# A change to a kernel

A Trainium2 kernel in Tile. Each change is traced through the code before it is run; then its result is given, and at the end why.

## The inputs

From the reference program:

~~~python
kernel_name = 'mk_conv_attn_hybrid_d4_conv_nchw256_e68af1'
~~~

The reference program's inputs, by name, type and shape:

~~~text
x: float32 [4, 256, 32, 32]
L0_conv_norm_g: float32 [256]
L0_conv_norm_b: float32 [256]
L0_conv_in_w: float32 [772, 256]
L0_conv_conv_w: float32 [512, 4]
L0_conv_conv_b: float32 [512]
L0_conv_dt_bias: float32 [4]
L0_conv_A_log: float32 [4]
L0_conv_Dp: float32 [4]
L0_conv_rms_w: float32 [256]
L0_conv_out_w: float32 [256, 256]
L0_conv_se1_w: float32 [64, 256]
L0_conv_se1_b: float32 [64]
L0_conv_se2_w: float32 [256, 64]
L0_conv_se2_b: float32 [256]
L1_conv_g_w: float32 [1, 256]
L1_conv_g_b: float32 [1]
L1_conv_theta_w: float32 [1, 256]
L1_conv_theta_b: float32 [1]
L1_conv_phi_w: float32 [1, 256]
L1_conv_phi_b: float32 [1]
L1_conv_w_w: float32 [256, 1]
L1_conv_w_b: float32 [256]
L1_conv_bn_gamma: float32 [256]
L1_conv_bn_beta: float32 [256]
L2_attn_Wq: float32 [256, 256]
L2_attn_bq: float32 [256]
L2_attn_Wk: float32 [256, 256]
L2_attn_bk: float32 [256]
L2_attn_Wv: float32 [256, 256]
L2_attn_bv: float32 [256]
L2_ffn_Wg: float32 [256, 8]
L2_ffn_bg: float32 [8]
L2_ffn_W1: float32 [8, 256, 1024]
L2_ffn_b1: float32 [8, 1024]
L2_ffn_W2: float32 [8, 1024, 256]
L2_ffn_b2: float32 [8, 256]
L3_attn_W_qk: float32 [2, 256, 256]
L3_attn_b_qk: float32 [2, 256]
L3_attn_W_v: float32 [256, 256]
L3_attn_b_v: float32 [256]
L3_attn_gamma: float32 [256]
L3_attn_beta: float32 [256]
L3_ffn_U_i: float32 [256, 256]
L3_ffn_V_i: float32 [256, 256]
L3_ffn_b_i: float32 [256]
L3_ffn_U_f: float32 [256, 256]
L3_ffn_V_f: float32 [256, 256]
L3_ffn_b_f: float32 [256]
L3_ffn_U_c: float32 [256, 256]
L3_ffn_V_c: float32 [256, 256]
L3_ffn_b_c: float32 [256]
L3_ffn_U_o: float32 [256, 256]
L3_ffn_V_o: float32 [256, 256]
L3_ffn_b_o: float32 [256]
~~~

## The kernel

This version passes the check below. Parts that the changes do not touch are left out, as marked.

~~~python
from contextlib import ExitStack
from types import SimpleNamespace
import concourse.bass as bass
import concourse.tile as tile
from concourse import mybir
from concourse._compat import with_exitstack
from concourse.masks import make_identity, make_lower_triangular, make_upper_triangular
F32 = mybir.dt.float32
BF16 = mybir.dt.bfloat16
I32 = mybir.dt.int32
AF = mybir.ActivationFunctionType
ALU = mybir.AluOpType
AX = mybir.AxisListType
PSUM = bass.MemoryType.PSUM
DRAM = bass.MemoryType.DRAM
P = 128
B = 4
L = 1024
T = B * L
D = 256
C = D // P
W = 512
NBLK = T // W
BPI = L // W
NT = T // P
TPI = L // P
TPB = W // P
EPS = 1e-5
NH = 4
HD = 64
NXBC = 4
DCONV = 4
NSE = 64
E = 8
HID = 1024
NHC = HID // P
TW = 256
SUB = TW // P
NE = NT - TPI
EARLY = (2 * NE * P - E * (TW - 1)) // TW
TILES = (2 * T + E * (TW - 1)) // TW - EARLY
FIRM = 2 * T // TW + E // 2 - EARLY
G = 16
AWAY = 1024.0
NMOE = C * HID + NHC * D + NHC + D
NG = 3
NJ = 4
SG = 8
COLS = {
# ... lines 50 to 53 left out
ROWS = {
# ... lines 55 to 57 left out
NCOL = sum(COLS.values())
NROW = sum(ROWS.values())
IN_ORDER = {
    mybir.EngineType.PE, mybir.EngineType.DVE, mybir.EngineType.Activation, mybir.EngineType.Pool
}
NW = {"w_l0": 260 + 512 + 256 + 64, "w_l2": 768 + 8, "w_l3": 768, "w_u": 768, "w_v": 768}
ZDT = D + NH
def _bc(ap, axis, n):
    a = ap.unsqueeze(axis)
    shape = list(a.shape)
    shape[axis] = n
    return a.to_broadcast(shape)
def _setup(s):
    nc = s.nc
    cols = s.const.tile([P, NCOL], F32, name="cols")
    nc.scalar.dma_start(cols, s.d["cols"])
    rows = s.const.tile([P, NROW], F32, name="rows")
    nc.scalar.dma_start(rows, s.d["rows"].to_broadcast([P, NROW]))
    s.col, s.row = {}, {}
    for held, sizes, src in ((s.col, COLS, cols), (s.row, ROWS, rows)):
        at = 0
# ... lines 79 to 81 left out
    s.ident = s.const.tile([P, P], F32, name="ident")
    make_identity(nc, s.ident)
    s.upper = s.const.tile([P, P], F32, name="upper")
    make_upper_triangular(nc, s.upper, diag=True)
    s.lower = s.const.tile([P, P], F32, name="lower")
    make_lower_triangular(nc, s.lower, diag=False)
    s.ones = s.const.tile([P, P], F32, name="ones")
    nc.vector.memset(s.ones, 1.0)
    s.rank = s.const.tile([P, E], F32, name="rank")
    for e in range(E):
        nc.vector.memset(s.rank[:, e : e + 1], float(E - e))
    s.power = s.const.tile([P, TPI], F32, name="power")
    nc.vector.memset(s.power, -0.5)
    s.xn = s.dram.tile([T + P, D + 2], F32, name="xn")
    s.xn_early = s.dram.tile([NE * P, D + 2], F32, name="xn_early")
    s.acc = s.dram.tile([T + P, D], F32, name="acc")
    zero = s.const.tile([P, D + 2], F32, name="zero")
# ... lines 99 to 101 left out
def _weights(s, name):
    w = s.wpool.tile([P, C, NW[name]], F32, name=name, tag="w")
    s.nc.scalar.dma_start(w, s.d[name].rearrange("(k p) n -> p k n", p=P))
    return w
def _moments(s, pool, src, n):
    nc = s.nc
    mv = pool.tile([P, n, 2], F32, name=f"mv{n}", bufs=3)
    for j in range(n):
        stats = pool.tile([P, nc.vector.BN_STATS_DIM], F32, name="stats", bufs=4)
        nc.vector.bn_stats(stats, src(j))
        nc.vector.bn_aggr(mv[:, j, :], stats)
    return mv
def _normalise(s, pool, dst, src, mv):
    _scaled(s, dst, src, mv, _rstd(s, pool, mv))
def _rstd(s, pool, mv):
    n = mv.shape[1]
    rstd = pool.tile([P, n], F32, name=f"rstd{n}", bufs=3)
    s.nc.gpsimd.tensor_scalar_add(rstd, mv[:, :, 1], EPS)
    s.nc.gpsimd.tensor_tensor(rstd, rstd, s.power[:, :n], ALU.pow)
    return rstd
def _scaled(s, dst, src, mv, rstd):
    for j in range(dst.shape[1]):
        s.nc.vector.tensor_scalar(
            dst[:, j, :], src[:, j, :], mv[:, j, 0:1], rstd[:, j : j + 1],
            ALU.subtract, ALU.mult,
        )
def _turn(s, p, src, k):
    for j in range(src.shape[1]):
        s.nc.tensor.transpose(p[:, j, :], src[:, j, bass.ts(k, P)], s.ident)
def _layer0_and_1(s):
    nc, tc = s.nc, s.tc
    off = DCONV - 1
    with ExitStack() as ctx:
        keep = ctx.enter_context(tc.tile_pool(name="l0_keep", bufs=1))
        w = keep.tile([P, C, NW["w_l0"]], F32, name="w_l0")
        nc.scalar.dma_start(w, s.d["w_l0"].rearrange("(k p) n -> p k n", p=P))
        se2 = keep.tile([NSE, D], F32, name="se2")
        nc.scalar.dma_start(se2, s.d["w_se2"])
        wide = keep.tile([P, 5, D], F32, name="wide")
# ... lines 141 to 143 left out
        v = SimpleNamespace(
# ... lines 145 to 147 left out
            of_x=keep.tile([P, NT, C, 3], F32, name="of_x"),
            of_y=keep.tile([P, NT, 3], F32, name="of_y"),
            xbc=[keep.tile([P, NXBC, off + L], F32, name=f"xbc{b}") for b in range(B)],
            zs=[keep.tile([P, TPI, D], F32, name=f"zs{b}") for b in range(B)],
            dtr=keep.tile([P, NT, NH], F32, name="dtr"),
            ss=keep.tile([P, NT], F32, name="ss"),
# ... lines 154 to 162 left out
        with ExitStack() as body:
            pools = SimpleNamespace(
                scan=body.enter_context(tc.tile_pool(name="ssm", bufs=2)),
                out=body.enter_context(tc.tile_pool(name="out", bufs=2)),
                ps=body.enter_context(tc.tile_pool(name="ssm_ps", bufs=2, space=PSUM)),
# ... lines 168 to 174 left out
def _project(s, v, keep):
    nc, tc = s.nc, s.tc
    off = DCONV - 1
    with ExitStack() as ctx:
        one = ctx.enter_context(tc.tile_pool(name="proj_one", bufs=1))
        pool = ctx.enter_context(tc.tile_pool(name="proj", bufs=2))
        ps = ctx.enter_context(tc.tile_pool(name="proj_ps", bufs=3, space=PSUM))
        turner = one.tile([P, C, 3 + P], F32, name="turner")
# ... lines 183 to 186 left out
        held = {}
        def load(i):
            b, t0 = divmod(i * W, L)
            x = pool.tile([P, C, W], F32, name="x", bufs=3)
            for k in range(C):
                nc.sync.dma_start(x[:, k, :], s.d["x"][b, k * P : (k + 1) * P, t0 : t0 + W])
            for j in range(TPB):
                n = i * TPB + j
                p = ps.tile([P, C, 3 + P], F32, name="p_x", bufs=2)
# ... lines 196 to 203 left out
            un = pool.tile([P, TPB, D], F32, name="un")
# ... lines 205 to 207 left out
        def turn(i):
            u = pool.tile([P, C, W], F32, name="u")
            for k in range(C):
                p = ps.tile([P, W], F32, name="p_w", bufs=4)
                _turn(s, p.rearrange("p (j t) -> p j t", t=P), held[i], k)
                nc.scalar.activation(
                    u[:, k, :], p, AF.Identity,
                    bias=s.col["norm_b"][:, k : k + 1], scale=s.col["norm_g"][:, k : k + 1],
                )
            held[i] = u
        def project(i):
            u = held.pop(i)
            b, t0 = divmod(i * W, L)
            for j in range(TPB):
                n = t0 // P + j
                p = ps.tile([P, ZDT], F32, name="p_z", bufs=2)
# ... lines 224 to 229 left out
            for m in range(NXBC):
                p = ps.tile([P, W], F32, name="p_w", bufs=4)
# ... lines 232 to 236 left out
        def convolve(b):
            for m in range(NXBC):
                x = v.xbc[b][:, m, :]
                acc = pool.tile([P, L], F32, name="acc")
# ... lines 241 to 263 left out
def _decays(s, keep, pool, ps, dtr):
    nc, tc = s.nc, s.tc
    shape = [P, NT, NH]
    dt = keep.tile(shape, F32, name="dt")
    a = keep.tile(shape, F32, name="a")
    head = keep.tile(shape, F32, name="head")
    total = keep.tile(shape, F32, name="total")
    tail = keep.tile(shape, F32, name="tail")
    e = pool.tile(shape, F32, name="e", bufs=1)
    nc.vector.scalar_tensor_tensor(e, dtr, -1.0, dtr, ALU.mult, ALU.max)
    nc.scalar.activation(e, e, AF.Exp, scale=-1.0)
    e1 = pool.tile(shape, F32, name="e1", bufs=1)
    nc.vector.tensor_scalar_add(e1, e, 1.0)
    num = pool.tile(shape, F32, name="num", bufs=1)
    nc.scalar.activation(num, e1, AF.Ln)
    none = pool.tile(shape, F32, name="none", bufs=1)
    nc.vector.tensor_single_scalar(none, e1, 1.0, ALU.is_equal)
    nc.vector.tensor_add(num, num, none)
    den = pool.tile(shape, F32, name="den", bufs=1)
# ... lines 283 to 287 left out
    na = pool.tile([P, NH], F32, name="na")
# ... lines 289 to 291 left out
    for mat, dst in ((s.upper, head), (s.ones, total), (s.lower, tail)):
        p = ps.tile([P, ZDT], F32, name="p_z", bufs=2)[:, : NT * NH]
# ... lines 294 to 297 left out
def _scan(s, v, pools, b):
    nc, pool, ps = s.nc, pools.scan, pools.ps
    (a, head), xbc, zs = v.decay, v.xbc[b], v.zs[b]
    off = DCONV - 1
    state = pool.tile([P, NH, HD], F32, name="state")
    for c in range(TPI):
# ... lines 304 to 306 left out
        ptr = ps.tile([P, 4, P], F32, name="ptr")
# ... lines 308 to 310 left out
        xb = pool.tile([P, 3, P], F32, name="xb")
        nc.scalar.copy(xb, ptr[:, :3, :])
        gm = pool.tile([P, P], F32, name="gm")
        nc.vector.tensor_mul(gm, ptr[:, 3, :], s.upper)
        xh = xb[:, :2, :].rearrange("p c (h d) -> p (c h) d", d=HD)
        au = pool.tile([P, NH, P], F32, name="au")
        for h in range(NH):
            nc.scalar.mul(au[:, h, :], s.upper, a[:, n, h : h + 1])
        pd = ps.tile([P, NH, P], F32, name="pd", bufs=1)
        nc.tensor.matmul(pd, s.lower, au, start=True, stop=True)
        m_h = pool.tile([P, NH, P], F32, name="m_h")
        nc.scalar.activation(m_h, pd, AF.Exp)
        nc.vector.tensor_mul(m_h, m_h, _bc(gm, 1, NH))
        xdt = pool.tile([P, NH, HD], F32, name="xdt")
        nc.gpsimd.tensor_mul(xdt, xh, _bc(v.dt[:, n, :], 2, HD))
        py = ps.tile([P, NH, HD], F32, name="py", bufs=1)
        for h in range(NH):
            nc.tensor.matmul(py[:, h, :], m_h[:, h, :], xdt[:, h, :], start=True, stop=True)
        y = pool.tile([P, NH, HD], F32, name="y")
        nc.gpsimd.tensor_mul(y, xh, _bc(s.row["Dp"], 2, HD))
        nc.vector.tensor_add(y, y, py)
        xw = pool.tile([P, NH, HD], F32, name="xw")
        nc.gpsimd.tensor_mul(xw, xh, _bc(v.tail[:, n, :], 2, HD))
        pst = ps.tile([P, 2, NH, HD], F32, name="pst")
        if c > 0:
            nc.tensor.matmul(pst[:, 0], cT, state, start=True, stop=True)
            y_in = pool.tile([P, NH, HD], F32, name="y_in")
# ... lines 338 to 347 left out
        sq = pool.tile([P, D], F32, name="sq")
        nc.scalar.activation(sq, zs[:, c, :], AF.Square, accum_out=v.ss[:, n : n + 1])
def _out(s, v, pools, b):
    nc, pool, ps = s.nc, pools.out, pools.ps
    def small(*shape):
        return ps.tile([P, W], F32, name="p_o")[: shape[0], : shape[1]]
    rstd = pool.tile([P, TPI], F32, name="rstd")
    nc.gpsimd.tensor_scalar(rstd, v.ss[:, bass.ts(b, TPI)], 1.0 / D, EPS, ALU.mult, ALU.add)
    nc.gpsimd.tensor_tensor(rstd, rstd, s.power, ALU.pow)
    yT = pool.tile([P, C, L], F32, name="yT", bufs=1)
    part = pool.tile([P, C, BPI], F32, name="part")
    for i in range(BPI):
        diag = pool.tile([P, TPB, P], F32, name="diag")
# ... lines 361 to 373 left out
    pooled = pool.tile([P, C], F32, name="pooled")
# ... lines 375 to 382 left out
    mean = pool.tile([P, C], F32, name="mean")
# ... lines 384 to 387 left out
    hdn = pool.tile([NSE, P], F32, name="hdn")
# ... lines 389 to 391 left out
    att = pool.tile([P, D], F32, name="att")
# ... lines 393 to 395 left out
    w = pool.tile([P, C, D + 3], F32, name="w_att")
    nc.vector.tensor_mul(w[:, :, :D], v.w_out, _bc(att, 1, C))
    for k in range(C):
        for j in range(3):
            junk = pool.tile([P, D], F32, name="junk")
# ... lines 401 to 413 left out
def _layer1(s, v):
    nc, tc = s.nc, s.tc
    with ExitStack() as ctx:
        pool = ctx.enter_context(tc.tile_pool(name="l1", bufs=1))
        ps = ctx.enter_context(tc.tile_pool(name="l1_ps", bufs=1, space=PSUM))
        def new(name, *shape):
            return pool.tile([P, *shape], F32, name=name)
# ... lines 421 to 434 left out
        dots = ps.tile([P, B], F32, name="dots")
        nc.tensor.matmul(dots, s.ones, dot, start=True, stop=True)
        y = s.l1_y = s.const.tile([P, NT], F32, name="l1_y")
# ... lines 438 to 442 left out
        def total(name, values):
            p = ps.tile([P, 1], F32, name=name)
            nc.tensor.matmul(p, s.ones, values, start=True, stop=True)
            mean = new(f"{name}_mean", 1)
            nc.vector.tensor_scalar_mul(mean, p, 1.0 / T)
            return mean
# ... lines 449 to 460 left out
        p = ps.tile([P, D], F32, name="p_row")
# ... lines 462 to 465 left out
        s.l1_row = s.const.tile([P, D], F32, name="l1_row")
        nc.vector.tensor_copy(s.l1_row, p)
def _layer2_attention(s):
# ... lines 469 to 474 left out
    mine = own.enter_context(tc.tile_pool(name="choice", bufs=2))
    one = own.enter_context(tc.tile_pool(name="choice_ps", bufs=1, space=PSUM))
    with ExitStack() as ctx:
        keep = ctx.enter_context(tc.tile_pool(name="l2_keep", bufs=1))
        pool = ctx.enter_context(tc.tile_pool(name="l2", bufs=2))
        ps = ctx.enter_context(tc.tile_pool(name="l2_ps", bufs=2, space=PSUM))
        def wide():
            return ps.tile([P, W], F32, name="p_w", bufs=3)
        def slim():
            return wide()[:, :D]
        def single():
            return one.tile([P, W], F32, name="p_one")
        m_qk = keep.tile([P, C, D], F32, name="m_qk")
        b_qk = keep.tile([P, C], F32, name="b_qk")
# ... lines 489 to 502 left out
        def front(b):
            v = SimpleNamespace(
                u=pool.tile([P, C, L], F32, name="u"), q=pool.tile([P, C, L], F32, name="q"),
                v=pool.tile([P, TPI, D], F32, name="v"),
            )
            un = {}
            def norm(i, parts=1):
                n = b * TPI + i * TPB
                un[i] = pool.tile([P, TPB, D], F32, name="un")
# ... lines 512 to 522 left out
            def turn(i):
                for k in range(C):
                    p = wide()
                    _turn(s, p.rearrange("p (j t) -> p j t", t=P), un[i], k)
                    dst = v.u[:, k, bass.ts(i, W)]
                    if k % 2:
                        nc.vector.tensor_copy(dst, p)
                    else:
                        nc.scalar.copy(dst, p)
            def query(i):
                for m in range(C):
                    p = wide()
                    for k in range(C):
                        nc.tensor.matmul(
                            p, m_qk[:, k, bass.ts(m, P)], v.u[:, k, bass.ts(i, W)],
                            start=k == 0, stop=k == C - 1,
                        )
                    nc.scalar.activation(
                        v.q[:, m, bass.ts(i, W)], p, AF.Identity, bias=b_qk[:, m : m + 1]
                    )
            def value(i):
                for n in range(i * TPB, (i + 1) * TPB):
                    p = slim()
                    for k in range(C):
                        nc.tensor.matmul(
                            p, v.u[:, k, bass.ts(n, P)], wv[:, k, :],
                            start=k == 0, stop=k == C - 1,
                        )
                    nc.vector.tensor_add(v.v[:, n, :], p, s.row["bv"])
# ... lines 552 to 556 left out
        def give(first, last, pool=mine, wide=wide):
            lg = pool.tile([P, TPB, E], F32, name="lg")
            xn = pool.tile([P, TPB, D + 2], F32, name="xn")
            xnT = pool.tile([P, C, W], F32, name="xnT", bufs=1)
            def slim():
                return wide()[:, :D]
            held = {}
            def moments(lo, hi):
                mine = s.rows[:, lo:hi, :]
                nc.sync.dma_start(s.acc[lo * P : hi * P, :].rearrange("(j p) d -> p j d", p=P), mine)
                mv = _moments(s, pool, lambda j: mine[:, j, :], hi - lo)
                held[lo] = mv, _rstd(s, pool, mv)
            def scaled(lo, hi):
                _scaled(s, xn[:, lo - first : hi - first, :D], s.rows[:, lo:hi, :], *held[lo])
            def norm(lo, hi):
                moments(lo, hi)
                scaled(lo, hi)
            def turn(lo, hi):
                for k in range(C):
                    p = wide()[:, : (hi - lo) * P]
                    _turn(
                        s, p.rearrange("p (j t) -> p j t", t=P),
                        xn[:, lo - first : hi - first, :D], k,
                    )
                    nc.scalar.copy(xnT[:, k, (lo - first) * P : (hi - first) * P], p)
            def logits(lo, hi):
                at = slice(lo - first, hi - first)
                p = slim()[:, : TPB * E].rearrange("p (j e) -> p j e", e=E)
                for j in range(lo - first, hi - first):
                    for k in range(C):
                        nc.tensor.matmul(
                            p[:, j, :], xnT[:, k, bass.ts(j, P)], w_gate[:, k, :],
                            start=k == 0, stop=k == C - 1,
                        )
                nc.vector.tensor_add(lg[:, at, :], p[:, at, :], _bc(s.row["bg"], 1, hi - lo))
            def choose():
                _choose(s, pool, lg, xn[:, :, D:], s.plan.picks[:, first:last])
                for held in (s.xn, s.xn_early)[: 2 if last <= NE else 1]:
                    nc.sync.dma_start(
                        held[first * P : last * P, :].rearrange("(j p) d -> p j d", p=P), xn
                    )
            def rank():
                both = _both(s, pool, first, last)
                _before(s, both, first, last)
                _left(s, _rank(s, pool, both, slim(), first, last), first, last)
# ... lines 602 to 606 left out
        def scores(g):
            b, j = divmod(g, TPI)
            v = images[b]
            p = ps.tile([P, BPI, W], F32, name="p_s")
# ... lines 611 to 616 left out
            top = pool.tile([P, 1], F32, name="top", bufs=4)
            nc.vector.tensor_reduce(top, p, AX.XY, ALU.max)
            nc.vector.tensor_scalar_mul(top, top, -scale)
            pr = pool.tile([P, L], F32, name="pr")
            total = pool.tile([P, 1], F32, name="total", bufs=4)
# ... lines 622 to 627 left out
        def turned(pr):
            prT = pool.tile([P, TPI, P], F32, name="prT")
            for h in range(BPI):
                p = wide()
                for m in range(TPB):
                    nc.tensor.transpose(
                        p[:, bass.ts(m, P)], pr[:, bass.ts(h * TPB + m, P)], s.ident
                    )
                dst = prT[:, h * TPB : (h + 1) * TPB, :].rearrange("p n t -> p (n t)")
                if h % 2:
                    nc.scalar.copy(dst, p)
                else:
                    nc.vector.tensor_copy(dst, p)
            return prT
        def product(g, prT, total):
            p = slim()
            for n in range(TPI):
                nc.tensor.matmul(
                    p, prT[:, n, :], images[g // TPI].v[:, n, :], start=n == 0, stop=n == TPI - 1
                )
            nc.vector.scalar_tensor_tensor(
                s.rows[:, g, :], p, total, s.rows[:, g, :], ALU.mult, ALU.add
            )
# ... lines 651 to 654 left out
        now, before = scores(0), None
        aside, given = [], []
# ... lines 657 to 681 left out
def _layer2_experts(s, beside):
    nc, tc, v = s.nc, s.tc, s.plan
    with ExitStack() as ctx:
        pool = ctx.enter_context(tc.tile_pool(name="moe", bufs=2))
        ps = ctx.enter_context(tc.tile_pool(name="moe_ps", bufs=2, space=PSUM))
        s.fetch.pools.append(pool)
        def aside(k):
            if k == 0:
                p = ps.tile([P, 2, TILES * SUB], F32, name="p_t", bufs=1)
                _table(s, pool, p, v.late)
            if k == EARLY // 2:
                beside()
# ... lines 694 to 702 left out
def _choose(s, pool, lg, gate, picks):
# ... lines 704 to 706 left out
    for i in range(2):
        pick = picks[:, :, i, :]
        top = pool.tile([P, TPB], F32, name=f"top{i}")
# ... lines 710 to 712 left out
        first = pool.tile([P, TPB], F32, name=f"first{i}")
# ... lines 714 to 723 left out
def _both(s, pool, first, last):
    v = s.plan
    both = pool.tile([P, TPB, E], F32, name="both")
    s.nc.vector.tensor_add(both, v.picks[:, first:last, 0, :], v.picks[:, first:last, 1, :])
    return both
def _before(s, both, first, last):
    v = s.plan
    for n in range(first + 1, last + 1):
        s.nc.vector.tensor_add(v.before[:, n, :], v.before[:, n - 1, :], both[:, n - 1 - first, :])
def _tile_weights(s, tab):
    nc, v = s.nc, s.plan
    n = tab.tiles
    past = v.past[:, :n, :]
    nc.vector.tensor_tensor(past, _bc(tab.end, 1, n), _bc(v.by_tile[:, :n], 2, E), ALU.is_le)
    expert = v.expert[:, :n]
    nc.vector.tensor_reduce(expert, past, AX.X, ALU.add)
    nc.vector.tensor_scalar_min(expert, expert, float(E - 1))
    nc.vector.scalar_tensor_tensor(
        tab.weights, expert, float(P), v.slot.to_broadcast([P, n]), ALU.mult, ALU.add
    )
def _of_picks(s, pool, name, values, n):
    nc, v = s.nc, s.plan
    small = pool.tile([P, E], BF16, name=f"{name}_e")
    nc.vector.tensor_copy(small, values)
    mine = pool.tile([P, 2 * n, E], BF16, name="mine", bufs=1)
    nc.vector.tensor_mul(
        mine, v.picks[:, :n].rearrange("p n i e -> p (n i) e"), _bc(small, 1, 2 * n)
    )
    which = pool.tile([P, 2 * n], F32, name=name, bufs=1)
    nc.vector.tensor_reduce(which, mine, AX.X, ALU.add)
    return which
def _plan_early(s, pool, slim):
# ... lines 756 to 770 left out
    stop = pool.tile([P, E], F32, name="stop")
# ... lines 772 to 799 left out
def _rank(s, pool, both, p, first, last):
# ... lines 801 to 805 left out
    own = pool.tile([P, TPB, 2, E], F32, name="own")
# ... lines 807 to 809 left out
    number = pool.tile([P, TPB, 2], F32, name="number")
    nc.vector.tensor_reduce(number, own, AX.X, ALU.add)
    whole = pool.tile([P, TPB, 2], I32, name="whole")
    nc.vector.tensor_scalar_add(whole, number, -1.0)
    bits = pool.tile([P, TPB, 2], I32, name="bits")
# ... lines 815 to 817 left out
    lane = pool.tile([P, TPB, 2], F32, name="lane")
    nc.vector.scalar_tensor_tensor(lane, half, -float(P), number, ALU.mult, ALU.add)
    return lane
def _left(s, lane, first, last):
    for n in range(first, last):
        for i in range(2):
            s.nc.vector.tensor_scalar(
                s.plan.left[:, n, i, :], s.plan.lanes, lane[:, n - first, i : i + 1], 1.0 - 2 * i,
                ALU.is_equal, ALU.mult,
            )
def _iota(s, pool, name, n, step, base=0, by_part=0, dtype=F32):
    v = pool.tile([P, n], dtype, name=name)
    s.nc.gpsimd.iota(
        v, pattern=[[step, n]], base=base, channel_multiplier=by_part,
        allow_small_or_imprecise_dtypes=True,
    )
    return v
def _table(s, pool, p_t, tab):
# ... lines 836 to 841 left out
    for g in range(2 * n // G):
        at = bass.ts(g, G)
        own = pool.tile([P, G, h], BF16, name="own")
# ... lines 845 to 847 left out
        right = pool.tile([P, G, 2, h], BF16, name="right")
# ... lines 849 to 858 left out
    at = pool.tile([P, 2, h], F32, name="at", bufs=1)
    nc.scalar.activation(at, p_t, AF.Abs)
    none = pool.tile([P, h], F32, name="none", bufs=1)
    nc.vector.tensor_scalar(none, at[:, 0, :], 0.0, v.spare, ALU.is_equal, ALU.mult)
    nc.vector.tensor_add(none, none, at[:, 0, :])
    row = pool.tile([P, h], F32, name="row", bufs=1)
# ... lines 865 to 868 left out
def _plan_constants(s, pool):
    nc = s.nc
    v = s.plan = SimpleNamespace()
    v.picks = pool.tile([P, NT, 2, E], BF16, name="picks")
    v.half = pool.tile([P, NT, 2], F32, name="half")
    v.left = pool.tile([P, NT, 2, P], BF16, name="left")
    v.before = pool.tile([P, NT + 1, E], F32, name="before")
# ... lines 876 to 878 left out
    ):
        setattr(v, name, pool.tile([P, *shape], F32, name=name))
    v.used = pool.tile([P, 1], I32, name="used")
    for name, tokens, tiles in (("early", NE, EARLY), ("late", NT, TILES)):
# ... lines 883 to 886 left out
        ):
            setattr(tab, key, pool.tile([P, *shape], dtype, name=f"{name}_{key}"))
# ... lines 889 to 894 left out
    v.slot = _iota(s, pool, "slot", 1, 0, by_part=1)
    v.slot1 = _iota(s, pool, "slot1", 1, 0, base=1, by_part=1)
    v.spare = _iota(s, pool, "spare", 1, 0, base=T + 1, by_part=1)
    v.tile_of = pool.tile([P, 2 * NT], BF16, name="tile_of")
# ... lines 899 to 902 left out
def _fetch(s, pool):
    nc = s.nc
    f = s.fetch = SimpleNamespace(pools=[pool], held=[], got=[], asked=0)
    def at(v, n):
        return bass.IndirectOffsetOnAxis(v[:, n : n + 1], 0)
    def weights(tab, i):
        k = f.asked % 3
        wt = f.pools[k // 2].tile([P, NMOE], F32, name=f"wt{k}", bufs=1)
        nc.gpsimd.indirect_dma_start(
            out=wt, out_offset=None, in_=s.d["moe"], in_offset=at(tab.weights, i)
        )
        f.asked += 1
        f.held.append(wt)
    def rows(tab, i):
        got = []
        for j in range(SUB):
            r = pool.tile([P, D + 2], F32, name=f"r{j}", bufs=4)
            nc.gpsimd.indirect_dma_start(
                out=r, out_offset=None, in_=tab.xn, in_offset=at(tab.rows, i * SUB + j)
            )
            got.append(r)
        f.got.append(got)
    f.weights, f.rows, f.at = weights, rows, at
def _fetch_first(s, tiles):
    s.fetch.rows(*tiles[0])
    s.fetch.weights(*tiles[0])
    for tile in tiles[1:3]:
        s.fetch.rows(*tile)
    s.fetch.weights(*tiles[1])
def _expert_tiles(s, pool, ps, tiles, aside=None):
    nc, tc, f = s.nc, s.tc, s.fetch
    def turn(rows):
        p_x = ps.tile([P, C, TW], F32, name="p_x", bufs=1)
        for j in range(SUB):
            for k in range(C):
                nc.tensor.transpose(
                    p_x[:, k, bass.ts(j, P)], rows[j][:, bass.ts(k, P)], s.ident
                )
        xT = pool.tile([P, C, TW], F32, name="xT")
        nc.vector.tensor_copy(xT, p_x)
        return xT
    xT = turn(f.got[0])
    for i, (tab, number) in enumerate(tiles):
        wt, mine = f.held.pop(0), f.got.pop(0)
# ... lines 947 to 956 left out
        hT = pool.tile([P, NHC, TW], F32, name="hT")
        for m in range(NHC):
            ph = ps.tile([P, TW], F32, name="ph")
# ... lines 960 to 966 left out
        for j in range(SUB):
            n = number * SUB + j
            po = ps.tile([P, D], F32, name="po")
# ... lines 970 to 973 left out
            gate = pool.tile([P, 3], F32, name="gate", bufs=4)
# ... lines 975 to 980 left out
            y = pool.tile([P, D], F32, name="y", bufs=4)
# ... lines 982 to 987 left out
def _layer3_attention(s):
# ... lines 989 to 991 left out
    with ExitStack() as ctx:
        u, a, lam, b_q = s.u, s.a, s.lam, s.b_q
        keep = ctx.enter_context(tc.tile_pool(name="l3_keep", bufs=1))
        wqT = keep.tile([P, C, D], F32, name="w_q")
        nc.scalar.dma_start(wqT, s.d["w_q"].rearrange("(k p) n -> p k n", p=P))
        bn = keep.tile([P, C, B, nc.vector.BN_STATS_DIM], F32, name="bn_stats")
        for k in range(C):
            nc.gpsimd.tensor_scalar_mul(b_q[:, k, :], s.ones, s.col["b_q"][:, k : k + 1])
        with ExitStack() as body:
            pool = body.enter_context(tc.tile_pool(name="l3", bufs=2))
            ps = body.enter_context(tc.tile_pool(name="l3_ps", bufs=2, space=PSUM))
            def front(b):
                un = pool.tile([P, TPI, D], F32, name="un")
                mine = s.rows[:, b * TPI : (b + 1) * TPI, :]
                for i in range(BPI):
# ... lines 1007 to 1011 left out
                    for k in range(C):
                        p = ps.tile([P, W], F32, name="p_w")
# ... lines 1014 to 1019 left out
                key = pool.tile([P, C, L], F32, name="key")
                total = pool.tile([P, C], F32, name="total")
                for m in range(C):
                    p = ps.tile([P, BPI, W], F32, name="p_k")
# ... lines 1024 to 1030 left out
                    top = pool.tile([P, 1], F32, name="top", bufs=4)
                    nc.vector.tensor_reduce(top, p, AX.XY, ALU.max, negate=True)
                    nc.scalar.activation(
                        key[:, m, :], p.rearrange("p i w -> p (i w)"), AF.Exp, bias=top,
                        accum_out=total[:, m : m + 1],
                    )
                nc.vector.reciprocal(total, total)
                return b, un, key, total
            def back(b, un, key, total):
                kt = pool.tile([P, TPI, D], F32, name="kt")
                for n in range(0, TPI, 2):
                    p = ps.tile([P, W], F32, name="p_w")
                    for i in range(2):
                        for m in range(C):
                            nc.tensor.transpose(
                                p[:, bass.ts(2 * i + m, P)], key[:, m, bass.ts(n + i, P)], s.ident
                            )
                    dst = kt[:, n : n + 2, :].rearrange("p n d -> p (n d)")
# ... lines 1049 to 1052 left out
                ut = pool.tile([P, C, D], F32, name="ut")
                for m in range(C):
                    p = ps.tile([P, D], F32, name="p_d")
                    for n in range(TPI):
                        nc.tensor.matmul(
                            p, un[:, n, bass.ts(m, P)], kt[:, n, :],
                            start=n == 0, stop=n == TPI - 1,
                        )
                    nc.scalar.copy(ut[:, m, :], p)
                for m in range(C):
                    p = ps.tile([P, D], F32, name="p_d")
# ... lines 1064 to 1071 left out
            p = ps.tile([P, W], F32, name="p_w")
            for _ in range(4):
                nc.tensor.matmul(p[:, :D], s.ident, s.rows[:, 0, :], start=True, stop=True)
            held = front(0)
            for b in range(B):
# ... lines 1077 to 1079 left out
        pool = ctx.enter_context(tc.tile_pool(name="l3_bn", bufs=2))
        ps = ctx.enter_context(tc.tile_pool(name="l3_bn_ps", bufs=2, space=PSUM))
        with tc.manual_schedule(engines=IN_ORDER):
            _layer3_first(s, pool, ps, bn, wq, wqT)
def _layer3_first(s, pool, ps, bn, wq, wqT):
    nc = s.nc
    u, a, lam, b_q = s.u, s.a, s.lam, s.b_q
    q = pool.tile([P, C, B, P], F32, name="q", bufs=1)
    for m in range(C):
        p = ps.tile([P, W], F32, name="p_w")
        for k in range(C):
            nc.tensor.matmul(
                p.rearrange("p (b t) -> p b t", b=B), wqT[:, k, bass.ts(m, P)],
# ... lines 1093 to 1095 left out
        nc.scalar.activation(
            q[:, m].rearrange("p b t -> p (b t)"), p, AF.Identity,
            bias=s.col["b_q"][:, m : m + 1],
        )
    p = ps.tile([P, W], F32, name="p_w")
    for _ in range(3):
        nc.tensor.matmul(p, s.ident, u[:, 0, :W], start=True, stop=True)
    mv = pool.tile([P, C, 2], F32, name="bn_mv", bufs=1)
    for m in range(C):
        nc.vector.bn_aggr(mv[:, m, :], bn[:, m].rearrange("p b d -> p (b d)"))
    scale = pool.tile([P, C], F32, name="bn_scale", bufs=1)
    nc.gpsimd.tensor_scalar_add(scale, mv[:, :, 1], EPS)
    nc.gpsimd.tensor_tensor(scale, scale, s.power[:, :C], ALU.pow)
    nc.gpsimd.tensor_mul(scale, scale, s.col["gamma"])
    def matrices(b, ms):
        def mm(p):
            for i, m in enumerate(ms):
                for k in range(C):
                    nc.tensor.matmul(
                        p[:, bass.ts(i, D)], wq[:, k, bass.ts(m, P)], lam[:, k, b, :],
                        start=k == 0, stop=k == C - 1,
                    )
        def out(p):
            nc.scalar.copy(
                a[:, ms[0] : ms[-1] + 1, b, :],
                p[:, : len(ms) * D].rearrange("p (m d) -> p m d", d=D),
            )
        return mm, out
    def bias(b):
        def mm(p):
            for k in range(C):
                nc.tensor.matmul(
                    p[:, :D], b_q[:, k, :], lam[:, k, b, :], start=k == 0, stop=k == C - 1
                )
        def out(p):
            nc.scalar.copy(s.bias[:, b, :], p[:, :D])
        return mm, out
    mine = s.rows.rearrange("p (b i) d -> p i b d", b=B)[:, 0]
    p_u = [ps.tile([P, 2, D], F32, name="p_u") for _ in range(B // 2)]
    moments = pool.tile([P, B, 2], F32, name="first_mv", bufs=1)
    un = pool.tile([P, B, D], F32, name="un", bufs=1)
    p_t = []
    between = [matrices(b, [m]) for b in range(B - 1) for m in range(C)]
    def other():
        mm, out = between.pop(0)
        p = ps.tile([P, D], F32, name="p_d")
        mm(p)
        out(p)
    def scaled(b):
        for m in range(C):
            v = lam[:, m, b, :]
            nc.vector.tensor_scalar(
                v, v, mv[:, m, 0:1], scale[:, m : m + 1], ALU.subtract, ALU.mult
            )
            nc.scalar.activation(v, v, AF.Identity, bias=s.col["beta"][:, m : m + 1])
    def added(b):
        nc.vector.tensor_add(mine[:, b, :], mine[:, b, :], p_u[b // 2][:, b % 2, :])
        stats = pool.tile([P, nc.vector.BN_STATS_DIM], F32, name="stats", bufs=4)
        nc.vector.bn_stats(stats, mine[:, b, :])
        nc.vector.bn_aggr(moments[:, b, :], stats)
    def normalised(first, last):
        at = slice(first, last)
        _normalise(s, pool, un[:, at, :], mine[:, at, :], moments[:, at, :])
    def turned(first, last):
        for k in range(C):
            for b in range(first, last):
                nc.tensor.transpose(p_t[k][:, bass.ts(b, P)], un[:, b, bass.ts(k, P)], s.ident)
    for b in range(B):
        scaled(b)
        for k in range(C):
# ... lines 1166 to 1169 left out
        if b < B - 1:
            other()
        if b > 0:
            added(b - 1)
    normalised(0, B // 2)
    added(B - 1)
    normalised(B // 2, B)
    other()
    other()
    p_t += [ps.tile([P, W], F32, name="p_w") for _ in range(C)]
    turned(0, B // 2)
    other()
    turned(B // 2, B)
    for k in range(C):
        dst = s.u3_first[:, k, :].rearrange("p (g b t) -> p b g t", b=B, t=SG)
        src = p_t[k].rearrange("p (b g t) -> p b g t", b=B, t=SG)
        if k % 2:
            nc.vector.tensor_copy(dst, src)
        else:
            nc.scalar.copy(dst, src)
    s.rest = [matrices(B - 1, list(range(C)))] + [bias(b) for b in range(B)]
def _lstm_constants(s, pool):
    nc = s.nc
    s.w_u, s.w_v = (pool.tile([P, C, NW[n]], F32, name=n) for n in ("w_u", "w_v"))
    for n, w in (("w_u", s.w_u), ("w_v", s.w_v)):
        nc.scalar.dma_start(w, s.d[n].rearrange("(k p) n -> p k n", p=P))
    for v in (s.w_u, s.w_v, s.row["b_lstm"].unsqueeze(1)):
        io = v.rearrange("p k (j g q) -> p (k j) g q", j=NJ, g=NG)[:, :, 1:, :]
        nc.vector.tensor_scalar_mul(io, io, 0.5)
    nc.vector.tensor_scalar_mul(s.w_v, s.w_v, 0.5)
    Q = NG * C * 32
    s.gate_bias = pool.tile([P, Q], F32, name="gate_bias")
    for j in range(NJ):
        at = slice(32 * j, 32 * (j + 1))
        nc.scalar.copy(s.gate_bias[at, :], s.row["b_lstm"][at, j * Q : (j + 1) * Q])
    s.top = pool.tile([P, P], F32, name="top_row")
    nc.vector.tensor_copy(s.top, s.ident[:, 0:1].to_broadcast([P, P]))
    s.pick = pool.tile([P, SG, NJ, 32], F32, name="pick")
    nc.gpsimd.memset(s.pick, 0.0)
    for t in range(SG):
        nc.vector.tensor_copy(
            s.pick[:, t, :, :B],
            s.ident.rearrange("p (j b t) -> p j b t", j=NJ, t=SG)[:, :, :, t],
        )
def _layer3_lstm(s):
    nc, tc = s.nc, s.tc
    w_u, w_v, bias, pick = s.w_u, s.w_v, s.gate_bias, s.pick
    S = C * B
    Q = NG * C * 32
    with ExitStack() as ctx:
        hp = ctx.enter_context(tc.tile_pool(name="lstm_h", bufs=1))
        pool = ctx.enter_context(tc.tile_pool(name="lstm", bufs=3))
        ps = ctx.enter_context(tc.tile_pool(name="lstm_ps", bufs=1, space=PSUM))
        hs = hp.tile([P, L, S], F32, name="hs")
        hv = hs.rearrange("p l (c b) -> p l c b", b=B)
        parts = [slice(g * C * 32, (g + 1) * C * 32) for g in range(NG)]
        pre = [
            [ps.tile([P, W], F32, name=f"pre{i}{g}")[:, : C * 32] for g in range(NG)]
            for i in range(2)
        ]
        tri = [hp.tile([P, 52], F32, name=f"tri{i}") for i in range(2)]
# ... lines 1231 to 1234 left out
        def aside():
            return ps.tile([P, W], F32, name="p_a")
        u3 = {0: s.u3_first}
        def applied(i):
            u3[i] = pool.tile([P, C, W], F32, name="u3", bufs=2)
            by_group = u3[i].rearrange("p c (g b t) -> p c b g t", b=B, t=SG)
            steps = []
            for b in range(B):
                n = b * TPI + i
                v = SimpleNamespace()
                def product(h, k, b=b, n=n, v=v):
                    if h == 0 and k == 0:
                        v.p = ps.tile([P, W], F32, name="p_u")[:, :D]
                        v.mv = pool.tile([P, 2], F32, name="mv")
                        v.stats = pool.tile([P, C, nc.vector.BN_STATS_DIM], F32, name="stats")
                    nc.tensor.matmul(
                        v.p[:, bass.ts(h, P)], s.u[:, k, bass.ts(n, P)] if k < C else s.top,
                        s.a[:, k, b, bass.ts(h, P)] if k < C else s.bias[:, b, bass.ts(h, P)],
                        start=k == 0, stop=k == C,
                    )
                def add(h, n=n, v=v):
                    mine = s.rows[:, n, bass.ts(h, P)]
                    nc.vector.tensor_add(mine, mine, v.p[:, bass.ts(h, P)])
                def stats(h, n=n, v=v):
                    nc.vector.bn_stats(v.stats[:, h, :], s.rows[:, n, bass.ts(h, P)])
                def moments(v=v):
                    nc.vector.bn_aggr(v.mv, v.stats.rearrange("p h d -> p (h d)"))
                    v.rstd = pool.tile([P, 1], F32, name="rstd")
                    nc.gpsimd.tensor_scalar_add(v.rstd, v.mv[:, 1:2], EPS)
                    nc.gpsimd.tensor_tensor(v.rstd, v.rstd, s.power[:, :1], ALU.pow)
                    nc.gpsimd.tensor_mul(v.mv[:, 0:1], v.mv[:, 0:1], v.rstd)
                    nc.gpsimd.tensor_scalar_mul(v.mv[:, 0:1], v.mv[:, 0:1], -1.0)
                def norm(n=n, v=v):
                    v.un = pool.tile([P, D], F32, name="un")
                    nc.scalar.activation(
                        v.un, s.rows[:, n, :], AF.Identity, bias=v.mv[:, 0:1], scale=v.rstd
                    )
                def turn(k, v=v):
                    v.t = aside()[:, :P]
                    nc.tensor.transpose(v.t, v.un[:, bass.ts(k, P)], s.ident)
                def out(k, b=b, v=v):
                    nc.scalar.copy(
                        by_group[:, k, b], v.t.rearrange("p (g t) -> p g t", t=SG)
                    )
                f = lambda g, *a: lambda: g(*a)
                steps += [(f(product, h, k), None, None) for h in range(2) for k in range(C + 1)]
                steps += [(None, None, f(g, h)) for g in (add, stats) for h in range(2)]
                steps += [(None, None, moments), (None, norm, None)]
                steps += [(f(turn, k), f(out, k), None) for k in range(C)]
            return steps
        xg = {}
        def inputs(i, now=False):
            xg[i] = pool.tile([P, Q], F32, name="xg", bufs=4)
            p = aside()[:, :Q]
            def mm(k):
                for j in range(NJ):
                    nc.tensor.matmul(
                        p[32 * j : 32 * (j + 1), :],
                        u3[i * SG // P][:, k, bass.ts(i % (P // SG), 32)],
                        w_u[:, k, j * Q : (j + 1) * Q], start=k == 0, stop=k == C - 1,
                    )
            def out():
                nc.scalar.copy(xg[i], p)
                nc.gpsimd.tensor_add(xg[i], xg[i], bias)
            if now:
                for k in range(C):
                    mm(k)
                nc.vector.tensor_add(xg[i], p, bias)
            return mm, out
        def residual(i):
            held = {}
            part = pool.tile([P, C, B, P], F32, name="part", bufs=2)
            def mm(c, b):
                held[c, b] = aside()[:, :P]
                nc.tensor.transpose(
                    held[c, b], s.rows[:, b * TPI + i, bass.ts(c, P)], s.ident
                )
            def out(c, b):
                nc.scalar.copy(part[:, c, b, :], held[c, b])
            def store(c, b, last):
                dst, h = part[:, c, b, :], hv[:, bass.ts(i, P), c, b]
                if last:
                    nc.vector.scalar_tensor_tensor(dst, h, 0.5, dst, ALU.mult, ALU.add)
                else:
                    half = pool.tile([P, P], F32, name="half")
                    nc.gpsimd.tensor_scalar_mul(half, h, 0.5)
                    nc.gpsimd.tensor_add(dst, dst, half)
                nc.sync.dma_start(s.out[b, c * P : (c + 1) * P, bass.ts(i, P)], part[:, c, b, :])
            return mm, out, store
        def inject(t):
            i, r = divmod(t, SG)
            for p, v in zip(pre[t % 2], parts):
                nc.tensor.matmul(
                    p, pick[:, r].rearrange("p j r -> p (j r)"), xg[i][:, v],
                    start=True, stop=t == 0,
                )
        ctx.enter_context(
            tc.manual_schedule(engines=IN_ORDER - {mybir.EngineType.Pool})
        )
        inputs(0, now=True)
        inject(0)
        def begun():
            held = {}
            def first():
                held["mm"], held["out"] = inputs(1)
                held["mm"](0)
            steps = [(first, None, None), (lambda: held["mm"](1), lambda: held["out"](), None)]
            for mm, out in s.rest[1:]:
                def product(mm=mm, out=out):
                    held["p"] = aside()
                    mm(held["p"])
                steps.append((product, lambda out=out: out(held["p"]), None))
            return steps
        stores = []
        for t in range(L):
            i, r = divmod(t, SG)
            if t % P == 0:
                mm_x, out_x, store_x = residual(t // P)
                ahead = applied(t // P + 1) if t // P + 1 < TPI else []
                if t == 0:
                    ahead = begun() + ahead
            mm = out = late = None
            if t == 0:
                p = aside()
                mm, out = lambda: s.rest[0][0](p), lambda: s.rest[0][1](p)
            elif i + 2 < L // SG and r in (1, 2):
                if r == 1:
                    mm_g, out_g = inputs(i + 2)
                mm = lambda: mm_g(r - 1)
                out = out_g if r == 2 else None
            elif t % 16 == 5:
                c, b = divmod(t % P // 16, B)
                mm, out = lambda: mm_x(c, b), lambda: out_x(c, b)
            elif ahead:
                mm, out, late = ahead.pop(0)
            z = tri[t % 2]
            if t > 0:
# ... lines 1372 to 1379 left out
            if t + 1 < L:
                inject(t + 1)
            if mm:
                mm()
            col = pool.tile([P, 2 * C, 32], F32, name="col")
            for g in range(2):
                nc.vector.transpose(
                    col[:, g * C : (g + 1) * C, :].rearrange("p n r -> p (n r)"), pre[t % 2][g]
                )
            nc.scalar.activation(
                z[:, 2:50].rearrange("p (g q) -> p g q", g=2)[:, :, ::3].rearrange(
                    "p g (k b) -> p (g k) b", k=C
                ),
                col[:, :, :B], AF.Tanh,
            )
            row = pool.tile([P, C * 32], F32, name="row")
            nc.scalar.activation(row, pre[t % 2][2], AF.Tanh)
            scan = pool.tile([P, 3 * S], F32, name="scan")
# ... lines 1398 to 1401 left out
            tc_ = pool.tile([P, S], F32, name="tc_")
# ... lines 1403 to 1405 left out
            gate = pool.tile([P, C, 32], F32, name="gate")
# ... lines 1407 to 1418 left out
            if t % P == P - 1:
                stores = [(store_x, c, b) for c in range(C) for b in range(B)]
            if stores and (t % 8 == 0 or t + 1 == L):
                for f, c, b in stores if t + 1 == L else [stores.pop(0)]:
                    f(c, b, t + 1 == L)
@with_exitstack
def conv_attn_hybrid_kernel(ctx: ExitStack, tc: tile.TileContext, d: dict, out: bass.AP):
    s = SimpleNamespace(tc=tc, nc=tc.nc, d=d, out=out)
    s.const = ctx.enter_context(tc.tile_pool(name="const", bufs=1))
    s.dram = ctx.enter_context(tc.tile_pool(name="dram", bufs=1, space=DRAM))
    rows = ExitStack()
    pool = rows.enter_context(tc.tile_pool(name="rows", bufs=1, side="right"))
    s.rows = pool.tile([P, NT, D], F32, name="rows")
    _setup(s)
    _layer0_and_1(s)
    s.wpool = ctx.enter_context(tc.tile_pool(name="weights", bufs=1))
    with tc.tile_pool(name="plan", bufs=1) as plan, tc.tile_pool(name="moe_in", bufs=1) as first:
# ... lines 1436 to 1438 left out
        s.tiles = [(v.early, i) for i in range(EARLY)] + [(v.late, i) for i in range(FIRM)]
        _layer2_attention(s)
        rows.close()
        lstm = ctx.enter_context(tc.tile_pool(name="lstm_const", bufs=1, side="right"))
        _layer2_experts(s, lambda: _lstm_constants(s, lstm))
    pool = ctx.enter_context(tc.tile_pool(name="rows", bufs=1))
    s.rows = pool.tile([P, NT, D], F32, name="rows")
    first = [slice(n, n + TPB // 2) for n in range(0, TPI, TPB // 2)]
    for at in first + [slice(n, n + TPB) for n in range(TPI, NT, TPB)]:
# ... lines 1448 to 1451 left out
    with tc.tile_pool(name="l3_u", bufs=1) as pool:
        s.u = pool.tile([P, C, T], F32, name="u")
        s.a = pool.tile([P, C, B, D], F32, name="a")
        s.bias = pool.tile([P, B, D], F32, name="bias")
        s.lam = pool.tile([P, C, B, D], F32, name="lam")
        s.b_q = pool.tile([P, C, P], F32, name="b_q")
        s.u3_first = pool.tile([P, C, W], F32, name="u3_first")
# ... lines 1459 to 1471 left out
    def chunks(v):
        return v.reshape(-1, P).T
    def gates(name):
        v = np.stack([lstm[f"{name}_{g}"].reshape(-1, C, NJ, 32) for g in ("c", "i", "o")])
        return v.transpose(1, 3, 0, 2, 4).reshape(v.shape[1], -1)
# ... lines 1477 to 1520 left out
def kernel(**inputs):
# ... lines 1522 to 1525 left out
    for name, a in _layout(inputs).items():
        arrays[f"in_{name}_dram"] = a
        d[name] = nc.dram_tensor(
            f"in_{name}_dram", a.shape, mybir.dt.from_np(a.dtype), kind="ExternalInput"
        ).ap()
    out = nc.dram_tensor("out_0_dram", (B, D, L), F32, kind="ExternalOutput").ap()
# ... lines 1532 to 1536 left out
~~~

## The check

Each version is built for the chip and then run in the instruction-level simulator with its race detector on. The run must end, and the outputs must be finite and agree with the reference within bounds. A version can fail by a data race, a semaphore race, a deadlock, NaN or inf, wrong values, a read of memory that it has not written, or a refusal by the build. The simulator fills memory that was never written with NaN and refuses most reads of bytes that still belong to an earlier tile. Tile gives a tile its slot at its first write; tiles of one tag take their slots in the order in which the code first writes them, while other ready work may be reordered; a deadlock over slots is found when the kernel is built.

## Change 1, to the kernel above

~~~diff
--- before.py
+++ after.py
@@ -1085,21 +1085,17 @@
     nc = s.nc
     u, a, lam, b_q = s.u, s.a, s.lam, s.b_q
     q = pool.tile([P, C, B, P], F32, name="q", bufs=1)
+    p_q = [ps.tile([P, W], F32, name="p_w") for _ in range(C)]
     for m in range(C):
-        p = ps.tile([P, W], F32, name="p_w")
         for k in range(C):
             nc.tensor.matmul(
-                p.rearrange("p (b t) -> p b t", b=B), wqT[:, k, bass.ts(m, P)],
+                p_q[m].rearrange("p (b t) -> p b t", b=B), wqT[:, k, bass.ts(m, P)],
                 u[:, k, :].rearrange("p (b t) -> p b t", b=B)[:, :, :P],
                 start=k == 0, stop=k == C - 1,
             )
-        nc.scalar.activation(
-            q[:, m].rearrange("p b t -> p (b t)"), p, AF.Identity,
-            bias=s.col["b_q"][:, m : m + 1],
-        )
-    p = ps.tile([P, W], F32, name="p_w")
-    for _ in range(3):
-        nc.tensor.matmul(p, s.ident, u[:, 0, :W], start=True, stop=True)
+    nc.scalar.activation(
+        q[:, 0].rearrange("p b t -> p (b t)"), p_q[0], AF.Identity, bias=s.col["b_q"][:, 0:1]
+    )
     mv = pool.tile([P, C, 2], F32, name="bn_mv", bufs=1)
     for m in range(C):
         nc.vector.bn_aggr(mv[:, m, :], bn[:, m].rearrange("p b d -> p (b d)"))
@@ -1135,7 +1131,7 @@
     moments = pool.tile([P, B, 2], F32, name="first_mv", bufs=1)
     un = pool.tile([P, B, D], F32, name="un", bufs=1)
     p_t = []
-    between = [matrices(b, [m]) for b in range(B - 1) for m in range(C)]
+    between = [matrices(b, [m]) for b in range(B) for m in range(C)]
     def other():
         mm, out = between.pop(0)
         p = ps.tile([P, D], F32, name="p_d")
@@ -1162,23 +1158,29 @@
                 nc.tensor.transpose(p_t[k][:, bass.ts(b, P)], un[:, b, bass.ts(k, P)], s.ident)
     for b in range(B):
         scaled(b)
+        if b == 1:
+            nc.vector.tensor_scalar_add(
+                q[:, 1].rearrange("p b t -> p (b t)"), p_q[1], s.col["b_q"][:, 1:2]
+            )
+    for b in range(B):
         for k in range(C):
             nc.tensor.matmul(
                 p_u[b // 2][:, b % 2, :], q[:, k, b, :], lam[:, k, b, :],
                 start=k == 0, stop=k == C - 1,
             )
-        if b < B - 1:
-            other()
-        if b > 0:
-            added(b - 1)
-    normalised(0, B // 2)
-    added(B - 1)
+    added(0)
+    added(1)
+    rstd = _rstd(s, pool, moments[:, : B // 2, :])
+    added(2)
+    _scaled(s, un[:, : B // 2, :], mine[:, : B // 2, :], moments[:, : B // 2, :], rstd)
+    added(3)
     normalised(B // 2, B)
-    other()
-    other()
+    for _ in range(5):
+        other()
     p_t += [ps.tile([P, W], F32, name="p_w") for _ in range(C)]
     turned(0, B // 2)
-    other()
+    for _ in range(3):
+        other()
     turned(B // 2, B)
     for k in range(C):
         dst = s.u3_first[:, k, :].rearrange("p (g b t) -> p b g t", b=B, t=SG)
@@ -1187,7 +1189,7 @@
             nc.vector.tensor_copy(dst, src)
         else:
             nc.scalar.copy(dst, src)
-    s.rest = [matrices(B - 1, list(range(C)))] + [bias(b) for b in range(B)]
+    s.rest = [bias(b) for b in range(B)]
 def _lstm_constants(s, pool):
     nc = s.nc
     s.w_u, s.w_v = (pool.tile([P, C, NW[n]], F32, name=n) for n in ("w_u", "w_v"))
@@ -1339,7 +1341,7 @@
                 held["mm"], held["out"] = inputs(1)
                 held["mm"](0)
             steps = [(first, None, None), (lambda: held["mm"](1), lambda: held["out"](), None)]
-            for mm, out in s.rest[1:]:
+            for mm, out in s.rest:
                 def product(mm=mm, out=out):
                     held["p"] = aside()
                     mm(held["p"])
@@ -1354,10 +1356,7 @@
                 if t == 0:
                     ahead = begun() + ahead
             mm = out = late = None
-            if t == 0:
-                p = aside()
-                mm, out = lambda: s.rest[0][0](p), lambda: s.rest[0][1](p)
-            elif i + 2 < L // SG and r in (1, 2):
+            if i + 2 < L // SG and r in (1, 2):
                 if r == 1:
                     mm_g, out_g = inputs(i + 2)
                 mm = lambda: mm_g(r - 1)
~~~

### Trace

1. Hunks in order.
 - Hunk 1 (`_layer3_first` head): both query tiles are made up front as `p_q`, tag `p_w`, two slots. The ACT evacuation stays for m=0 only. The dummy matmuls into a third `p_w` tile are removed.
 - Hunk 2: `between` covers `range(B)`, so 8 entries instead of 6.
 - Hunk 3: the loop over b is split. `q[:, 1]` is now written by VectorE from `p_q[1]` after `scaled(1)`. All `p_u` matmuls follow. `normalised(0, B // 2)` becomes `_rstd` plus `_scaled` with `added(2)` between. `other()` runs 5 and 3 times.
 - Hunk 4: `s.rest` holds the four `bias(b)` pairs only.
 - Hunk 5: `begun` iterates all of `s.rest`.
 - Hunk 6: the `t == 0` branch of the LSTM side work goes, so t=0 falls through the `elif` chain. This touches tag `p_a` in `lstm_ps`.

2. Tag `p_w` in `l3_bn_ps` (bufs=2). First writes in code order: `p_q[0]`, `p_q[1]`, `p_t[0]`, `p_t[1]`. `p_q[0]` is last read by the ACT Identity, and `p_q[1]` by `nc.vector.tensor_scalar_add(... p_q[1], ...)`. Both readers come before `turned(0, B // 2)` and neither depends on `p_t`. Each tile is 512 fp32, one bank; `p_w`, `p_u`, `p_d` take 2+2+2 = 6 banks. The slots do not cross here.

3. Are the operands of the new VectorE write legal? Output `q[:, 1]` is `[P, B*P]` fp32 in SBUF, the input is one PSUM tensor, and the scalar is `[P, 1]` fp32 in SBUF. The Trainium skill's PSUM page allows VectorE at most one PSUM tensor input, and pointer scalars do not count. It also adds the same bias as the removed ACT form. Legal, with the same value.

4. Is all of `q` written before `p_u` reads it? The `p_u` matmuls sit in the second `for b` loop, after all four `scaled(b)` calls, and `q[:, 1]` is written at b=1 of the first loop. Trip b=0 reads `q[:, 0, 0]`, `q[:, 1, 0]`, `lam[:, :, 0]`; trip b=3 reads `lam[:, :, 3]`, already scaled. Tile tracks these dependencies, and PE order cannot block DVE because no `scaled` call waits for `p_u`. The middle of that loop body has its `p_u` matmul lines printed in the diff. In one bank, b=0 finishes k=1 before b=1 starts with k=0 and `start=True`; clearing bits leaves b=0's data alone. That closes it.

5. Counts in `other()`: 5+3 = 8 pops against 4·2 = 8 entries. First pop (b=0, m=0), fifth (b=2, m=0), last (b=3, m=1). Each writes `a[:, m:m+1, b, :]`, so the matrix for b=3 that `s.rest[0]` used to give is now made here, from `lam[:, k, 3, :]` after `scaled(3)`. `p_d` has two slots, and each tile is copied by ACT right after its two matmuls. `a` is complete.

6. `_rstd(s, pool, moments[:, : B // 2, :])` takes n=2 and makes tag `rstd2` with bufs=3; `normalised(B // 2, B)` makes a second. `added(0)` and `added(1)` write `moments[:, 0:2]` before the Pool reads it. `_scaled` iterates `dst.shape[1]` = 2 and reads `mv[:, j, 0:1]` and `rstd[:, j : j + 1]`, both present. `un` for 0 and 1 is written before `turned(0, 2)`. Nothing is wrong here.

7. Hunks 4 and 5: `begun` now yields 2+4 = 6 steps, as before (`s.rest[1:]` also had four). The list is the same; only the moment at which it is popped may move.

8. Hunk 6, run by hand. `SG` = 8, `L // SG` = 128. `applied(1)` and `begun()` set `ahead` at t=0.
 - t=0: i=0, r=0. The test `r in (1, 2)` fails, `t % 16 == 5` fails, `elif ahead` pops `(first, None, None)`. `first` calls `inputs(1)`, which does `p = aside()[:, :Q]`, then `held["mm"](0)`: four matmuls with k=0, `start` true, `stop` false. Call this tile A1.
 - t=1: r=1 and i+2 = 2 < 128. `inputs(2)` makes another `p = aside()[:, :Q]`, A2, and `mm_g(0)` writes it.
 - t=2: `mm_g(1)` writes A2 and `out_g` copies it with ACT.
 - t=3: r=3, so `ahead` pops the second step: `held["mm"](1)` writes A1 again, then `held["out"]()` reads A1.
 So A1 spans t=0 to t=3, with A2's first write in between at t=1.

9. How many slots has `p_a`? `aside` is `return ps.tile([P, W], F32, name="p_a")` with no `bufs`, and `ps` is `tc.tile_pool(name="lstm_ps", bufs=1, space=PSUM)`. One slot. Count of banks: six `pre{i}{g}` tags, plus `p_a`, plus `p_u`, is 8, all of PSUM. There is no second bank that A2 could take.

10. Could the scheduler move the t=3 matmuls ahead of those of t=1? The loop runs under `tc.manual_schedule(engines=IN_ORDER - {mybir.EngineType.Pool})`, which leaves PE, DVE and Activation in the set named `IN_ORDER`. The PE order is therefore A1 k=0, the t=1 work with A2 k=0, A2 k=1, then A1 k=1. A2's first write needs A1 released. A1's release depends on all its accessors, including the `mm(1)` matmuls of t=3 and the copy `nc.scalar.copy(xg[i], p)`. Those matmuls stand behind A2's write on the same PE queue. The cycle closes on every schedule.

11. Why did the earlier order avoid it? At t=0 the removed branch took its own `aside()` with mm and out in one step. At t=1 and t=2 `inputs(2)` began and ended. `first` was popped at t=3 and the second step at t=4, next to each other, before the `mm_x` of t=5. Removing the t=0 branch shifted `first` across the `r in (1, 2)` pair. The suspicion is thus confirmed by the lines themselves.

12. Remaining places, briefly. Other `ahead` entries use `p_a` within a single step (`turn` with `out(k)`, bias `product` with its out), so they do not straddle. `applied`'s product steps use `p_u` and may straddle t=r 1 and 2 without harm, since those use `p_a`. `xg` has bufs=4, so its slots do not bind. The left-out lines 1372–1379 and those among 1398–1418 concern the recurrence and are not needed for the finding.

13. Weighing: `_layer3_first` shows no fault in the printed lines. The single fault is the cycle over the one `p_a` slot at t=0 to t=3 of the LSTM loop, certain on every order that PE is allowed, and met when the build allots slots, before any value is computed. The forecast is that the build reports a deadlock.

Verdict before the run: it deadlocks (chance of passing: 3 in 100).

### Result

The version deadlocked.

~~~text
DeadlockException: Deadlock detected!
Tile p_a_9774 (needed by I-9802, InstMatmult from kernel.py::1293) is waiting for a slot of tag 'p_a' (without tag= or offset=, a tile's tag is its name) of pool 'lstm_ps' (bufs=1); all of that tag's slots are held by p_a_9754.
If the tiles on a line above must be live at the same time, raise bufs= for their tag or give some of them another tag.
  line 1531, in kernel: with tile.TileContext(nc) as tc:
~~~

## Trying a fix

Steps 8 to 10 found it: `p_a_9754` is A1, holding the only slot (`bufs=1`) from t=0 to t=3, and `p_a_9774`, needed by matmul I-9802, is A2. A repair must keep both steps of `inputs(1)` adjacent; starting `ahead` after t=0 does so.

~~~diff
--- before.py
+++ after.py
@@ -1365,5 +1365,5 @@
                 c, b = divmod(t % P // 16, B)
                 mm, out = lambda: mm_x(c, b), lambda: out_x(c, b)
-            elif ahead:
+            elif ahead and t > 0:
                 mm, out, late = ahead.pop(0)
             z = tri[t % 2]
~~~

With t=0 idle, `inputs(2)` opens and closes its `p_a` tile at t=1 and t=2, and `inputs(1)` at t=3 and t=4, before `mm_x` at t=5 and `inject(8)` at t=7. The first 128 trips offer 87 places for 6+56 steps, so none is lost. The remaining risk is a fault in the reordered `_layer3_first` that the build deadlock hid; its slots and counts look sound. Chance of passing: 90 in 100.

The patched version passed the check.

The patched version passed: with `ahead` held back at t=0 the build finishes and the simulator accepts the order and values; it was not run on a chip. The patch cures the fault, since the two steps of `inputs(1)` now fall at t=3 and t=4. It gives up the side step at t=0. `begun` was another place: one step could issue both k of `inputs(1)` and its copy. So the try's "must keep both steps of `inputs(1)` adjacent" is too strict; it is enough that no other tile of `p_a` is first written between them. The try also rests on left-out lines: no printed line of the loop calls `out`, so it is inferred that each copy is issued in the trip that sets it. No run tested the hunks of `_layer3_first` alone.

## Why change 1 failed

The rule that decides the case comes from the message and from `aside`: the sole slot of tag `p_a` goes to a later tile only once its holder is released, and under `tc.manual_schedule` the matmuls that finish the holder cannot pass the ones that wait for the slot.

In the first kernel the `t == 0` branch protected these lines. It used its own tile in one step and took the place of t=0 in the `elif` chain, so `first` was popped only at t=3, after `inputs(2)` had ended at t=2.

On a chip. The build stops while the instructions are being ordered, so no program exists and nothing reaches a chip.

The trace in hindsight. The real cause was reached. Step 8 decided it by running t=0 to t=3 by hand; step 9 supplied the single slot and step 10 the PE order that closes the cycle. The recounts hold: 8 pops against 8 entries, 2+4 = 6 steps from `begun`, 6+1+1 = 8 PSUM banks.

Step 12 describes left-out lines as the recurrence, which is a guess and likely incomplete: no printed line of the loop calls `out` or `late`, so left-out lines likely call them. The finding does not rest on it, since the matmuls of t=3 alone hold the tile. The patched version keeps the changed `_layer3_first` and passes, which settles for the simulator the risk that the try named there.

To carry over. When a change moves queued steps in a loop under a fixed engine order, rerun the trips that it shifts. While live tiles hold all slots of a tag, the next first write of that tag must not stand ahead of the accesses that would free a slot, where those accesses are behind it on the same engine or otherwise wait for it.
